# A change to a kernel

A Trainium2 kernel in raw Bass. Each change is traced through the code before it is run; then its result is given, and at the end why.

## The inputs

From the reference program:

~~~python
kernel_name = 'mk_vit_tower_postln_d1_tok_img1024_r4_6b3ebd'
~~~

The reference program's inputs, by name, type and shape:

~~~text
x: float32 [16, 3, 96, 96]
L0_tok_W_lin: float32 [256, 768]
L0_tok_b_lin: float32 [256]
L0_tok_class_token: float32 [1, 1, 256]
L0_tok_position_embeddings: float32 [1, 37, 256]
L0_attn_Wq: float32 [256, 1024]
L0_attn_Wk: float32 [256, 1024]
L0_attn_Wv: float32 [256, 512]
L0_attn_Wa: float32 [256, 8]
L0_attn_Wb: float32 [256, 8]
L0_attn_Wg: float32 [256, 512]
L0_attn_Wo: float32 [512, 256]
L0_attn_A_log: float32 [8]
L0_attn_dt_bias: float32 [8]
L0_attn_conv_q: float32 [1024, 4]
L0_attn_conv_k: float32 [1024, 4]
L0_attn_conv_v: float32 [512, 4]
L0_attn_o_norm_w: float32 [64]
L0_ffn_weight_q: int8 [256, 256]
L0_ffn_weight_scale: float32 [256]
L0_ffn_bias: float32 [256]
~~~

## The kernel

This version passes the check below. Parts that the changes do not touch are left out, as marked.

~~~python
from contextlib import ExitStack
import numpy as np
import concourse.bass as bass
from concourse import mybir
F32 = mybir.dt.float32
BF16 = mybir.dt.bfloat16
I8 = mybir.dt.int8
I32 = mybir.dt.int32
ALU = mybir.AluOpType
ACT = mybir.ActivationFunctionType
AX = mybir.AxisListType
P = 128
NSEQ, T, TP = 16, 37, 40
SEAT = 64
NCP = NSEQ // 2
ROWS = SEAT + TP
NTOK = NSEQ * T
HSEQ = NSEQ // 2
HTOK = HSEQ * T
D = 256
DC = D // P
NF = 6
NPATCH = T - 1
HPATCH = HSEQ * NPATCH
H, KD, VD = 8, 128, 64
NPAIR = H // 2
KS = 4
BL = 10
NB = TP // BL
CW = NCP * TP
EPS_NORM2 = 1e-12
EPS_RMS = 1e-5
EPS_LN = 1e-5
EPS_Q = 1e-6
MAGIC = 12582912.0
LOWM, LOWU = BL // 2, BL // 2 - 1
LOWN = (LOWM - 1) * LOWU
HIGHN = (BL - LOWM) * (BL - 1)
NR = LOWN + HIGHN
TRI = 2 * BL
QCOL = 488
GCOL = 384
PARA = 32
XPW = KS - 1 + NSEQ * TP
NC = 5
WARM = 8
# ... lines 47 to 53 stand in the diff
C_ME = C_IDB + CW
C_MD = C_ME + TP
# ... lines 56 to 62 stand in the diff
    return 0 if n < len(GROUPS[0]) else 1
def vit_layer(nc, xT, wlin, wq, wk, wv, wg, wab, wo, pos, vecs, taps, adt, onw, consts, sels, wffn, fvec, out):
    with ExitStack() as ctx:
        def sb(name, shape, dt=F32):
            return ctx.enter_context(nc.sbuf_tensor(name, shape, dt))
        def bank2(name):
            return ctx.enter_context(nc.psum_tensor(name, [P, 2, 512], F32))
        def sem(name):
            return ctx.enter_context(nc.semaphore(name))
        x_sb = sb("x_sb", [P, 2, NF, HPATCH])
        wlin_sb = sb("wlin_sb", [P, NF, D])
        cst = sb("cst", [P, C_END])
        pos_sb = sb("pos_sb", [P, DC, T])
        vec_sb = sb("vec_sb", [P, 2, DC])
        tap_sb = sb("tap_sb", [P, NPAIR * NC * KS])
        wab_sb = sb("wab_sb", [P, DC, 2 * H])
        adt_sb = sb("adt_sb", [PARA + H, 2])
        onw_sb = sb("onw_sb", [P, 1])
        wk_sb = sb("wk_sb", [P, NPAIR, DC, 2 * KD])
        wq_sb = sb("wq_sb", [P, NPAIR, DC, 2 * KD])
        wv_sb = sb("wv_sb", [P, NPAIR, DC, 2 * VD])
        wg_sb = sb("wg_sb", [P, NPAIR, DC, 2 * VD])
        wo_sb = sb("wo_sb", [P, NPAIR, D])
        wf8 = sb("wf8", [P, DC * D // 4], I32)
        wf = sb("wf", [P, DC, D], BF16)
        fv_sb = sb("fv_sb", [P, 2, D])
        idb16 = sb("idb16", [P, P], BF16)
        hT = sb("hT", [P, DC, NTOK])
        clsp = sb("clsp", [P, DC])
        posb = sb("posb", [P, DC, NPATCH])
        ebeta = sb("ebeta", [ROWS, NCP * H])
        ebeta1 = sb("ebeta1", [ROWS, NCP * H])
        rbeta = sb("rbeta", [ROWS, NCP * H])
        beta = sb("beta", [ROWS, NCP, H])
        expA = sb("expA", [PARA + H, 1])
        negA = sb("negA", [PARA + H, 1])
        zabs, zexp, zln, zpos, zsp = [sb(n, [PARA + H, HTOK]) for n in ("zabs", "zexp", "zln", "zpos", "zsp")]
        alpha = sb("alpha", [PARA + H, CW])
        rest = [sb(f"rest{j}", [PARA + H, CW]) for j in range(2)]
        mid = sb("mid", [PARA + H, CW], BF16)
        parts = sb("parts", [ROWS, 2, CW], BF16)
        sel32 = sb("sel32", [ROWS, H * ROWS])
        sel = sb("sel", [ROWS, H * ROWS], BF16)
        xp = [sb(f"xp{c}", [P, XPW]) for c in range(NC)]
        conv = [sb(f"conv{c}", [P, NTOK]) for c in range(NC)]
# ... lines 108 to 110 left out
        gateT = sb("gateT", [P, NPAIR, NTOK])
        dec = [sb(f"dec{h}", [ROWS, CW]) for h in range(2)]
        E = [[sb(f"E{p}{h}", [ROWS, NCP, 2, TP]) for h in range(2)] for p in range(2)]
        xgd = sb("xgd", [ROWS, 2 * NCP, BL])
        xgc = sb("xgc", [ROWS, 2 * NCP, BL])
        n2r = sb("n2r", [ROWS, 2 * NCP])
        n2 = sb("n2", [ROWS, 2 * NCP])
        rk2 = sb("rk2", [ROWS, 2 * NCP])
        cs = sb("cs", [ROWS, 2 * NCP])
        kn = [sb(f"kn{p}", [ROWS, 2 * NCP]) for p in range(2)]
        eq = sb("eq", [ROWS, 2, 2, NCP])
        half_c = sb("half_c", [ROWS, 2 * NCP])
        mhalf_c = sb("mhalf_c", [P, NCP])
        spr = [sb(f"spr{h}", [ROWS, NCP, NR]) for h in range(2)]
        tri = sb("tri", [ROWS, 2, NCP, BL])
        tric = sb("tric", [ROWS, 2, NCP, BL])
        tmp = sb("tmp", [ROWS, 2, NCP, BL])
        T0 = [sb(f"T0{h}", [ROWS, NCP, TP]) for h in range(2)]
        Zm = [sb(f"Zm{h}", [ROWS, NCP, TP]) for h in range(2)]
        Pm = [sb(f"Pm{h}", [ROWS, NCP, TP]) for h in range(2)]
        R = sb("R", [ROWS, NCP, 2, VD])
        W = [sb(f"W{h}", [ROWS, NCP, TP]) for h in range(2)]
        osb = [sb(f"osb{h}", [ROWS, NCP, VD]) for h in range(2)]
        osq = [sb(f"osq{h}", [ROWS, NCP, VD]) for h in range(2)]
        osum = [sb(f"osum{h}", [ROWS, NCP]) for h in range(2)]
        omean = [sb(f"omean{h}", [ROWS, NCP]) for h in range(2)]
        onrm = [sb(f"onrm{h}", [ROWS, NCP]) for h in range(2)]
        ogn = sb("ogn", [ROWS, NCP, 2, VD])
        OT = sb("OT", [P, NPAIR, NTOK])
        def tiles_in(flat, j=0):
            return flat[:, j * NT * D:(j + 1) * NT * D].rearrange("p (n d) -> p n d", d=D)
        h1, h1b = [tiles_in(x_sb[:, :, :, :].rearrange("p a f n -> p (a f n)"), j) for j in range(2)]
        hr = tiles_in(wlin_sb[:, :, :].rearrange("p f n -> p (f n)"))
        f2, x2 = [tiles_in(KQ[h][:, :, :, :].rearrange("p n x t -> p (n x t)")) for h in range(2)]
        hq = sb("hq", [P, NT, D], BF16)
        hqT = sb("hqT", [P, NT, DC, P], BF16)
        res = sb("res", [P, NT, D])
        st1 = sb("st1", [P, NT, 6])
        mv1 = sb("mv1", [P, NT, 2])
        rs1 = sb("rs1", [P, NT])
        amax = sb("amax", [P, NT])
        qs = sb("qs", [P, NT])
# ... lines 153 to 164 stand in the diff
        mask_d = cst[0:ROWS, C_MD:C_MD + TP]
        place = cst[0:ROWS, C_LOC:C_LOC + BL]
        def own_mask(b, r):
            return cst[r, C_DB + b * TP:C_DB + (b + 1) * TP]
        PA, PS, PR, PY = bank2("PA"), bank2("PS"), bank2("PR"), bank2("PY")
        PSN = PS[:, :, :].rearrange("p b n -> p (b n)").rearrange("p (n c) -> p n c", c=P)
        PYN = PY[:, :, :].rearrange("p b n -> p (b n)").rearrange("p (n c) -> p n c", c=P)
        SC = (PSN, PYN)
        XG = PR[0:ROWS, :, GCOL:GCOL + NCP * BL].rearrange("p h (n m) -> p h n m", m=BL)
        HOME = (PS, PY)
        PAN = PA[:, :, :].rearrange("p b n -> p (b n)").rearrange("p (n c) -> p n c", c=P)
        PX = [(PR[:, 0, :], PR[:, 1, :], PS[:, 0, :])[n // 2][0:rows_of(n), (n % 2) * D:(n % 2 + 1) * D] for n in range(NT)]
        PF = [(PY[:, 0, :], PY[:, 1, :], PS[:, 1, :])[n // 2][0:rows_of(n), (n % 2) * D:(n % 2 + 1) * D] for n in range(NT)]
        PQT = [PA[:, group_of(n), :].bitcast(BF16)[:, (n % 3) * DC * P:(n % 3 + 1) * DC * P]
               .rearrange("p (c t) -> p c t", c=DC)[:, :, 0:rows_of(n)] for n in range(NT)]
# ... lines 180 to 189 stand in the diff
        zeroed = sem("zeroed")
        warm_zeroed = sem("warm_zeroed")
        patch_done = sem("patch_done")
        h_step = sem("h_step")
        beta_done = sem("beta_done")
        alphaz_done = sem("alphaz_done")
        beta_act = sem("beta_act")
        alpha_act = sem("alpha_act")
        alpha_dve = sem("alpha_dve")
        beta_dve = sem("beta_dve")
        parts_step = sem("parts_step")
        proj_done = [sem(f"proj_done{c}") for c in range(NC)]
        xp_copied = [sem(f"xp_copied{c}") for c in range(NC)]
        gate_done = [sem(f"gate_done{x}") for x in range(2)]
        gate_silu = [sem(f"gate_silu{x}") for x in range(2)]
        conv0_made = [sem(f"conv0_made{c}") for c in range(NC)]
        conv_tap = [sem(f"conv_tap{c}") for c in range(NC)]
        silu_done = [sem(f"silu_done{c}") for c in range(NC)]
        sq_done = [sem(f"sq_done{h}") for h in range(2)]
        qnorm_done = [sem(f"qnorm_done{h}") for h in range(2)]
        eq_made = sem("eq_made")
        vtrans_done = [sem(f"vtrans_done{x}") for x in range(2)]
        r_made = [sem(f"r_made{x}") for x in range(2)]
        spread_a_done = [sem(f"spread_a_done{h}") for h in range(2)]
        decay_scanned = [sem(f"decay_scanned{h}") for h in range(2)]
        scores_done = [sem(f"scores_done{h}") for h in range(2)]
        e_made = [sem(f"e_made{h}") for h in range(2)]
        gather_done = [sem(f"gather_done{h}") for h in range(2)]
        blk_step = sem("blk_step")
        kn_made = sem("kn_made")
        xgc_made = sem("xgc_made")
        spread_made = [sem(f"spread_made{h}") for h in range(2)]
        rep_done = [sem(f"rep_done{h}") for h in range(2)]
        tri_step = sem("tri_step")
        t0_made = [sem(f"t0_made{h}") for h in range(2)]
        z_done = [sem(f"z_done{h}") for h in range(2)]
        p_done = [sem(f"p_done{h}") for h in range(2)]
        round_done = [sem(f"round_done{h}") for h in range(2)]
        z_masked = [sem(f"z_masked{h}") for h in range(2)]
        p_copied = [sem(f"p_copied{h}") for h in range(2)]
        o_done = [sem(f"o_done{h}") for h in range(2)]
        w_made = [sem(f"w_made{h}") for h in range(2)]
        osb_made = [sem(f"osb_made{h}") for h in range(2)]
        osq_made = [sem(f"osq_made{h}") for h in range(2)]
        o_step = [sem(f"o_step{h}") for h in range(2)]
        onrm_made = [sem(f"onrm_made{h}") for h in range(2)]
        ogn_made = [sem(f"ogn_made{h}") for h in range(2)]
        otrans_done = [sem(f"otrans_done{x}") for x in range(2)]
        ot_made = sem("ot_made")
        wo_ready = sem("wo_ready")
        ffn_weights_made = sem("ffn_weights_made")
# ... lines 241 to 246 stand in the diff
        q_step = [sem(f"q_step{g}") for g in range(2)]
        hr_made = sem("hr_made")
        hq_made = sem("hq_made")
        qT_done = sem("qT_done")
        hqT_made = sem("hqT_made")
        ffn_done = sem("ffn_done")
        scaled_made = sem("scaled_made")
        x2_made = [sem(f"x2_made{g}") for g in range(2)]
        ln2_step = [sem(f"ln2_step{g}") for g in range(2)]
        rs2_made = sem("rs2_made")
        nmr_made = sem("nmr_made")
        res_made = sem("res_made")
        late_res_made = sem("late_res_made")
        stored = sem("stored")
        block = ctx.enter_context(nc.Block())
        @block.sync
        def _(sp):
            for j in range(NF):
                sp.dma_start(x_sb[:, 0, j, :], xT[0, j]).then_inc(patch_loaded[j], 16)
                sp.dma_start(wlin_sb[:, j, :], wlin[j]).then_inc(patch_loaded[j], 16)
# ... lines 267 to 279 stand in the diff
            sp.dma_start(onw_sb[:, :], onw).then_inc(tail_loaded, 16)
            n0 = len(GROUPS[0])
            sp.wait_ge(res_made, n0)
            sp.dma_start(out[0:n0 * P, :].rearrange("(n p) d -> p n d", p=P), res[:, 0:n0, :]).then_inc(stored, 16)
            sp.wait_ge(late_res_made, 1)
            sp.dma_start(out[3 * P:4 * P, :], res[:, 3, :]).then_inc(stored, 16)
            sp.wait_ge(late_res_made, 2)
            sp.dma_start(out[4 * P:NTOK, :], res[0:TAIL, 4, :]).then_inc(stored, 16)
            sp.wait_ge(stored, 16 * 3)
        @block.gpsimd
        def _(gp):
            for c in range(NC):
                gp.memset(xp[c][:, :], 0.0).then_inc(zeroed, 1)
            gp.memset(alpha[:, :], 0.0).then_inc(zeroed, 1)
            gp.memset(parts[:, :, :], 0.0).then_inc(zeroed, 1)
            for h in range(2):
                gp.memset(KQ[h][:, :, :, T:], 0.0).then_inc(zeroed, 1)
                gp.memset(qsq[h][:, :, T:], 0.0).then_inc(zeroed, 1)
            gp.memset(vT[:, :].rearrange("p (n s) -> p n s", s=SEAT)[:, :, T:], 0.0).then_inc(zeroed, 1)
# ... lines 299 to 304 stand in the diff
            gp.wait_ge(cst_loaded, 16)
            gp.wait_ge(zeroed, ZEROED)
            def k_norm(v):
                gp.wait_ge(blk_step, 5 * v + 3)
                if v > 1:
                    gp.wait_ge(r_made[0], v - 1)
                    gp.wait_ge(r_made[1], v - 1)
                gp.tensor_tensor(kn[v % 2][:, :], n2[:, :], half_c[:, :], ALU.pow).then_inc(kn_made, 1)
            def o_scale(h, u):
                gp.wait_ge(o_step[h], 2 * u + 2)
                if u > 0:
                    gp.wait_ge(ogn_made[h], u)
                gp.tensor_tensor(onrm[h][:, :], omean[h][:, :], mhalf_c[0:ROWS, :], ALU.pow).then_inc(onrm_made[h], 1)
            def o_normed(h, u):
                gp.wait_ge(onrm_made[h], u + 1)
                gp.wait_ge(osb_made[h], u + 1)
                if u > 0:
                    gp.wait_ge(otrans_done[0], u)
                    gp.wait_ge(otrans_done[1], u)
                gp.tensor_tensor(ogn[:, :, h, :], osb[h][:, :, :], onrm[h][:, :].unsqueeze(2).broadcast_to([ROWS, NCP, VD]),
                                 ALU.mult).then_inc(ogn_made[h], 1)
            k_norm(0)
            k_norm(1)
            o_scale(1, 0)
            o_normed(1, 0)
            o_scale(0, 0)
            o_normed(0, 0)
            k_norm(2)
            k_norm(3)
            o_scale(0, 1)
            o_scale(1, 1)
            o_normed(0, 1)
            o_normed(1, 1)
            o_scale(0, 2)
            o_scale(1, 2)
            o_normed(0, 2)
            o_normed(1, 2)
            o_scale(0, 3)
            o_scale(1, 3)
# ... lines 344 to 354 stand in the diff
                gp.tensor_tensor(h1b[0:r, n, :], h1[0:r, n, :], fv_sb[0:r, 1, :], ALU.add).then_inc(h1b_made, 1)
            def residual(n):
# ... lines 357 to 370 stand in the diff
            act.dma_start(vec_sb[:, :, :], vecs).then_inc(small_loaded, 16)
            act.dma_start(wab_sb[:, :, :], wab).then_inc(small_loaded, 16)
            act.dma_start(adt_sb[:, :], adt).then_inc(small_loaded, 16)
            act.dma_start(tap_sb[:, :], taps).then_inc(small_loaded, 16)
            def copy_xp(c, half, w):
                if w > 0:
                    act.wait_ge(conv_tap[c], 3 * w)
                dst = xp[c][:, KS - 1:XPW].rearrange("p (n t) -> p n t", t=TP)
                act.wait_ge(proj_done[c], 2 * w + half + 1)
                act.activation(dst[:, half * HSEQ:(half + 1) * HSEQ, 0:T],
                               PA[:, half, 0:HTOK].rearrange("p (n t) -> p n t", t=T),
                               ACT.Copy).then_inc(xp_copied[c], 1)
            def tap0(c, w):
                act.wait_ge(xp_copied[c], 2 * w + 2)
                if w > 0:
                    act.wait_ge(silu_done[c], w)
                j = (w * NC + c) * KS
                act.activation(conv[c][:, :].rearrange("p (n t) -> p n t", t=T),
                               xp[c][:, 0:NSEQ * TP].rearrange("p (n t) -> p n t", t=TP)[:, :, 0:T], ACT.Copy,
                               scale=tap_sb[:, j:j + 1]).then_inc(conv0_made[c], 1)
            def silu(c, w):
                act.wait_ge(conv_tap[c], 3 * w + 3)
                src = conv[c][:, :].rearrange("p (n t) -> p n t", t=T)
                if c < 4:
                    if w > 0:
                        act.wait_ge(scores_done[c // 2], w)
                    dst = KQ[c // 2][:, :, c % 2, 0:T]
                else:
                    if w > 0:
                        act.wait_ge(vtrans_done[0], w)
                        act.wait_ge(vtrans_done[1], w)
                    dst = vT[:, :].rearrange("p (n s) -> p n s", s=SEAT)[:, :, 0:T]
                act.activation(dst, src, ACT.Silu).then_inc(silu_done[c], 1)
            def square_q(h, v):
                act.wait_ge(silu_done[2 * h + 1], v + 1)
                if v > 0:
                    act.wait_ge(qnorm_done[h], v)
                act.activation(qsq[h][:, :, 0:T], KQ[h][:, :, 1, 0:T], ACT.Square).then_inc(sq_done[h], 1)
            def gate(half, p):
                act.wait_ge(gate_done[half], p + 1)
                act.activation(gateT[:, p, half * HTOK:(half + 1) * HTOK], PA[:, half, 0:HTOK],
                               ACT.Silu).then_inc(gate_silu[half], 1)
            def copy_p(h, u):
# ... lines 414 to 416 left out
                act.activation(Pm[h][:, :, :].rearrange("p n t -> p (n t)"), HOME[h][0:ROWS, 1, 0:NCP * TP],
                               ACT.Copy).then_inc(p_copied[h], 1)
# ... lines 419 to 423 left out
            def copy_o(h, u):
# ... lines 425 to 427 left out
                act.activation(osb[h][:, :, :].rearrange("p n v -> p (n v)"), HOME[h][0:ROWS, 1, :], ACT.Copy).then_inc(osb_made[h], 1)
            def softplus_abs():
                act.wait_ge(alphaz_done, 1)
                act.activation(zabs[:, :], PY[0:PARA + H, 0, 0:HTOK], ACT.Abs, bias=adt_sb[:, 1:2]).then_inc(alpha_act, 1)
            def softplus_log():
# ... lines 433 to 435 left out
                act.activation(zln[:, :], zexp[:, :], ACT.Ln, bias=1.0).then_inc(alpha_act, 1)
# ... lines 437 to 446 left out
            act.wait_ge(zeroed, ZEROED)
# ... lines 448 to 528 left out
            copy_xp(3, 1, 3)
            tap0(3, 3)
            tap0(2, 3)
            copy_xp(4, 0, 2)
            copy_xp(4, 1, 2)
            tap0(4, 2)
            copy_p(0, 1)
            silu(1, 3)
            copy_p(1, 1)
            copy_xp(4, 0, 3)
            silu(4, 2)
            copy_xp(4, 1, 3)
            gate(1, 0)
            tap0(4, 3)
            gate(0, 0)
            square_o(1, 1)
            square_o(0, 1)
            gate(1, 1)
            silu(3, 3)
            copy_o(1, 1)
            square_q(0, 3)
            gate(1, 2)
            copy_o(0, 1)
            silu(2, 3)
            copy_p(1, 2)
            gate(0, 1)
            silu(0, 3)
            square_q(1, 3)
            copy_p(0, 2)
            gate(0, 2)
            silu(4, 3)
            square_o(1, 2)
            copy_o(1, 2)
            square_o(0, 2)
            copy_o(0, 2)
            copy_p(1, 3)
            copy_p(0, 3)
            gate(1, 3)
            square_o(0, 3)
            copy_o(0, 3)
            square_o(1, 3)
            copy_o(1, 3)
            gate(0, 3)
            def norm1(n):
                act.wait_ge(nm1_made, group_of(n) + 1)
# ... lines 574 to 605 stand in the diff
            dve.wait_ge(small_loaded, 16 * 5)
            for m in range(DC):
                dve.tensor_scalar(posb[:, m, :], pos_sb[:, m, 1:T], vec_sb[:, 0, m:m + 1], None, ALU.add).then_inc(h_step, 1)
            dve.tensor_tensor(clsp[:, :], vec_sb[:, 1, :], pos_sb[:, :, 0], ALU.add).then_inc(h_step, 1)
            dve.wait_ge(zeroed, ZEROED)
            dve.wait_ge(h_step, 3)
            hv = hT[:, :, :].rearrange("p c (n t) -> p c n t", t=T)
            for m in range(DC):
                dve.tensor_copy(hv[:, m, :, 0], clsp[:, m:m + 1].broadcast_to([P, NSEQ])).then_inc(h_step, 1)
            for half in range(2):
                for m in range(DC):
                    dve.wait_ge(patch_done, half * DC + m + 1)
                    src = (PA, PS)[m][:, half, 0:HPATCH].rearrange("p (n t) -> p n t", t=NPATCH)
                    dve.tensor_tensor(hv[:, m, half * HSEQ:(half + 1) * HSEQ, 1:T], src,
                                      posb[:, m:m + 1, :].broadcast_to([P, HSEQ, NPATCH]),
                                      ALU.add).then_inc(h_step, 1)
            def tap(c, j, w):
                if j == 1:
                    dve.wait_ge(conv0_made[c], w + 1)
                else:
                    dve.wait_ge(conv_tap[c], 3 * w + j - 1)
                i = (w * NC + c) * KS + j
                y_c = conv[c][:, :].rearrange("p (n t) -> p n t", t=T)
                dve.scalar_tensor_tensor(y_c, xp[c][:, j:j + NSEQ * TP].rearrange("p (n t) -> p n t", t=TP)[:, :, 0:T],
                                         tap_sb[:, i:i + 1], y_c, ALU.mult, ALU.add).then_inc(conv_tap[c], 1)
            def softplus_max():
                dve.wait_ge(alpha_act, 2)
                dve.tensor_scalar(zpos[:, :], PY[0:PARA + H, 0, 0:HTOK], adt_sb[:, 1:2], 0.0, ALU.add, ALU.max).then_inc(alpha_dve, 1)
            def softplus_sum():
                dve.wait_ge(alpha_act, 4)
                dve.wait_ge(alpha_dve, 2)
                dve.tensor_tensor(zsp[:, :], zln[:, :], zpos[:, :], ALU.add).then_inc(alpha_dve, 1)
            def make_beta():
                dve.wait_ge(beta_act, 1)
                dve.tensor_scalar(ebeta1[:, :], ebeta[:, :], 1.0, None, ALU.add).then_inc(beta_dve, 1)
                dve.wait_ge(beta_dve, 1)
                dve.reciprocal(rbeta[:, :], ebeta1[:, :]).then_inc(beta_dve, 1)
                dve.wait_ge(beta_dve, 2)
                dve.tensor_scalar(beta[:, :, :].rearrange("p n h -> p (n h)"), rbeta[:, :], 2.0, None, ALU.mult).then_inc(beta_dve, 1)
            def split_alpha():
                dve.wait_ge(sel_loaded, 16)
                dve.tensor_copy(sel[:, :], sel32[:, :]).then_inc(parts_step, 1)
                dve.wait_ge(alpha_act, 5)
# ... lines 649 to 651 left out
                dve.tensor_tensor(rest[0][:, :], alpha[:, :], parts[0:n, 0, :], ALU.subtract).then_inc(parts_step, 1)
# ... lines 653 to 656 left out
                dve.tensor_tensor(rest[1][:, :], rest[0][:, :], mid[:, :], ALU.subtract).then_inc(parts_step, 1)
                dve.wait_ge(parts_step, 6)
                dve.tensor_copy(parts[0:n, 1, :], rest[1][:, :]).then_inc(parts_step, 1)
            def scan(h, v):
# ... lines 661 to 665 left out
                dve.tensor_tensor_scan(dec[h][:, :], PR[0:ROWS, h, 0:CW], idb, 0.0,
                                       ALU.mult, ALU.add).then_inc(decay_scanned[h], 1)
# ... lines 668 to 677 left out
            def block_scales(v):
# ... lines 679 to 685 left out
                dve.tensor_reduce(n2r[:, :], xgd[:, :, :], AX.X, ALU.add).then_inc(blk_step, 1)
# ... lines 687 to 690 left out
            def scaled_block(v):
                b = 5 * v
                dve.wait_ge(blk_step, b + 3)
                dve.reciprocal(rk2[:, :], n2[:, :]).then_inc(blk_step, 1)
# ... lines 695 to 737 left out
            def sub_difference(m, v):
                dve.wait_ge(tri_step, v * TRI + 2 * (BL - m))
                dve.tensor_tensor(tri[:, :, :, 0:m], tri[:, :, :, 0:m], tmp[:, :, :, 0:m], ALU.subtract).then_inc(tri_step, 1)
# ... lines 741 to 754 left out
            def rhs(half, v):
# ... lines 756 to 760 left out
                n = slice(half * NCP // 2, (half + 1) * NCP // 2)
# ... lines 762 to 770 left out
            def w_round(h, j, u):
# ... lines 772 to 775 left out
                dve.tensor_tensor(W[h][:, :, :], Pm[h][:, :, :],
                                  HOME[h][0:ROWS, 0, 0:NCP * TP].rearrange("p (n t) -> p n t", t=TP),
                                  ALU.subtract).then_inc(w_made[h], 1)
            def o_norm(h, u):
# ... lines 780 to 782 left out
                dve.tensor_reduce(osum[h][:, :], osq[h][:, :, :], AX.X, ALU.add).then_inc(o_step[h], 1)
                dve.wait_ge(o_step[h], 2 * u + 1)
                dve.wait_ge(eq_made, u + 1)
                dve.scalar_tensor_tensor(omean[h][:, :], osum[h][:, :], 1.0 / VD, eq[:, u % 2, h, :],
                                         ALU.mult, ALU.add).then_inc(o_step[h], 1)
# ... lines 788 to 1008 left out
            sub_difference(6, 3)
            sub_product(5, 3)
            sub_difference(5, 3)
            w_round(0, 2, 2)
            sub_product(4, 3)
            gated(0)
            sub_difference(4, 3)
            w_round(1, 2, 2)
            sub_product(3, 3)
            sub_difference(3, 3)
            sub_product(2, 3)
            sub_difference(2, 3)
            sub_product(1, 3)
            sub_difference(1, 3)
            sub_end(3)
            expand(1, 3)
            expand(0, 3)
            q_norm(3)
            o_norm(0, 2)
            rhs(1, 3)
            z_masked_out(1, 3)
            z_masked_out(0, 3)
            w_round(0, 0, 3)
            rhs(0, 3)
            w_round(1, 0, 3)
            o_norm(1, 2)
            w_round(0, 1, 3)
            gated(1)
            w_round(1, 1, 3)
            w_round(0, 2, 3)
            ffn_weights()
            w_round(1, 2, 3)
            o_norm(0, 3)
            o_norm(1, 3)
            gated(2)
            gated(3)
            def bank_full(n):
                return min(n // 2 * 2 + 2, NT)
            def moments(g, norm, step):
                st, mv = ((st1, mv1), (st2, mv2))[norm]
                k = len(GROUPS[g])
                t = slice(GROUPS[g][0], GROUPS[g][-1] + 1)
                for i, n in enumerate(GROUPS[g]):
# ... lines 1052 to 1069 stand in the diff
                    r = rows_of(n)
                    dve.wait_ge(h1_made, n + 1)
                    dve.tensor_reduce(amax[0:r, n:n + 1], h1[0:r, n, :], AX.X, ALU.max, apply_absolute_value=True).then_inc(q_step[g], 1)
                dve.wait_ge(q_step[g], len(GROUPS[g]))
                dve.tensor_scalar(qs[:, t], amax[:, t], EPS_Q, 1.0 / 127.0, ALU.max, ALU.mult).then_inc(q_step[g], 1)
                dve.wait_ge(q_step[g], len(GROUPS[g]) + 1)
                dve.reciprocal(rqs[:, t], qs[:, t]).then_inc(q_step[g], 1)
            def clip(g):
                for n in GROUPS[g]:
                    dve.wait_ge(qT_done, GROUPS[g][-1] + 1)
                    dve.tensor_scalar(hqT[:, n, :, 0:rows_of(n)], PQT[n], -128.0, 127.0, ALU.max, ALU.min).then_inc(hqT_made, 1)
            def scaled(g):
                for n in GROUPS[g]:
                    r = rows_of(n)
                    dve.wait_ge(ffn_done, min(bank_full(n), GROUPS[g][-1] + 1))
                    dve.scalar_tensor_tensor(f2[0:r, n, :], PF[n], qs[0:r, n:n + 1], fv_sb[0:r, 0, :],
                                             ALU.mult, ALU.mult).then_inc(scaled_made, 1)
            def residuals():
                for n in GROUPS[1]:
                    r = rows_of(n)
                    dve.wait_ge(scaled_made, n + 1)
                    dve.wait_ge(h1b_made, n + 1)
                    dve.tensor_tensor(x2[0:r, n, :], f2[0:r, n, :], h1b[0:r, n, :], ALU.add).then_inc(x2_made[1], 1)
            def stats2(g):
                for i, n in enumerate(GROUPS[g]):
                    r = rows_of(n)
                    dve.wait_ge(x2_made[g], i + 1)
                    dve.bn_stats(st2[0:r, n, :], x2[0:r, n, :]).then_inc(ln2_step[g], 1)
                moments(g, 1, ln2_step)
            def late_norm2():
                dve.wait_ge(rs2_made, 2)
                for n in GROUPS[1]:
                    r = rows_of(n)
# ... lines 1103 to 1121 stand in the diff
            pe.wait_ge(warm_zeroed, 1)
            for i in range(WARM):
                pe.matmul((PY, PR, PS, PA)[i // 2][:, i % 2, :], warm[:, 0:P], warm[:, :], start=True, stop=True)
            for half in range(2):
                for j in range(NF):
                    if half == 0:
                        pe.wait_ge(patch_loaded[j], 32)
                    else:
                        pe.wait_ge(late_patch_loaded[j], 16)
                    for m in range(DC):
                        mm = pe.matmul((PA, PS)[m][:, half, 0:HPATCH], wlin_sb[:, j, m * P:(m + 1) * P],
                                       x_sb[:, half, j, :], start=(j == 0), stop=(j == NF - 1))
                        if j == NF - 1:
                            mm.then_inc(patch_done, 1)
            read = {}
            def take(bank, sem, value):
                if bank in read:
                    pe.wait_ge(*read[bank])
                read[bank] = (sem, value)
# ... lines 1141 to 1154 stand in the diff
                                   hT[:, k, half * HTOK:(half + 1) * HTOK], start=(k == 0), stop=(k == DC - 1))
                mm.then_inc(gate_done[half], 1)
            def alpha_of():
                for par in range(2):
                    for c in range(DC):
                        mm = pe.matmul(PY[par * PARA:par * PARA + H, 0, 0:HTOK], wab_sb[:, c, 0:H],
                                       hT[:, c, :].rearrange("p (n x t) -> p n x t", x=2, t=T)[:, :, par, :],
                                       start=(c == 0), stop=(c == DC - 1))
                mm.then_inc(alphaz_done, 1)
            def beta_of():
                for n in range(NCP):
                    for s in range(2):
                        for c in range(DC):
                            at = (2 * n + s) * T
                            mm = pe.matmul(PR[s * SEAT:s * SEAT + T, 0, n * H:(n + 1) * H], hT[:, c, at:at + T], wab_sb[:, c, H:2 * H],
                                           start=(c == 0), stop=(c == DC - 1))
                mm.then_inc(beta_done, 1)
            def spread_alpha(h, v):
                if v > 0:
                    pe.wait_ge(parts_step, 7)
                    pe.wait_ge(tri_step, v * TRI - 2)
                    pe.wait_ge(eq_made, v)
                else:
                    pe.wait_ge(cst_loaded, 16)
                    pe.wait_ge(sel_loaded, 16)
                    pe.wait_ge(alpha_act, 5)
                    pe.wait_ge(beta_act, 1)
                at = (2 * v + h) * ROWS
                if v == 0:
                    n = PARA + H
                    mm = pe.matmul(PR[0:ROWS, h, 0:CW], sel32[0:n, at:at + ROWS], alpha[:, :], start=True, stop=True)
                else:
                    for j in range(2):
                        mm = pe.matmul(PR[0:ROWS, h, 0:CW], sel[:, at:at + ROWS], parts[:, j, :], start=(j == 0), stop=(j == 1))
                mm.then_inc(spread_a_done[h], 1)
            def scores(h, v):
                pe.wait_ge(silu_done[2 * h], v + 1)
                pe.wait_ge(silu_done[2 * h + 1], v + 1)
                if v == 0:
                    pe.wait_ge(alpha_dve, 2)
                take(("home", h, 0), e_made[h], v + 1)
                take(("home", h, 1), e_made[h], v + 1)
# ... lines 1197 to 1209 left out
            def replicate(h, v):
                pe.wait_ge(spread_made[h], 2 * v + 2)
                for s in range(2):
                    r = slice(s * SEAT, s * SEAT + TP)
# ... lines 1214 to 1222 left out
            def gather(h, v):
                pe.wait_ge(e_made[h], v + 1)
                for b in range(NB):
                    for s in range(2):
                        r = slice(s * SEAT, s * SEAT + TP)
# ... lines 1228 to 1230 left out
            def z_product(h, u):
                pe.wait_ge(t0_made[h], u + 1)
                take(("home", h, 0), z_masked[h], u + 1)
                for n in range(NCP):
                    for s in range(2):
                        r = slice(s * SEAT, s * SEAT + TP)
# ... lines 1237 to 1239 left out
            def p_product(h, u):
                pe.wait_ge(t0_made[h], u + 1)
                take(("home", h, 1), p_copied[h], u + 1)
                for n in range(NCP):
                    for s in range(2):
                        r = slice(s * SEAT, s * SEAT + TP)
# ... lines 1246 to 1248 left out
            def inverse_round(h, j, u):
# ... lines 1250 to 1256 left out
                for n in range(NCP):
                    for s in range(2):
                        r = slice(s * SEAT, s * SEAT + TP)
                        mm = pe.matmul(HOME[h][r, 0, n * TP:(n + 1) * TP], Zm[h][r, n, :], moving[r, n, :], start=True, stop=True)
                mm.then_inc(round_done[h], 1)
            def output(h, u):
# ... lines 1263 to 1266 left out
                for n in range(NCP):
                    for s in range(2):
                        r = slice(s * SEAT, s * SEAT + TP)
# ... lines 1270 to 1278 left out
            def first_out(n):
                t = slice(n * P, n * P + rows_of(n))
                pe.wait_ge(wo_ready, 1)
                pe.wait_ge(ot_made, 2)
                pe.wait_ge(tri_step, NPAIR * TRI - 2)
                pe.wait_ge(eq_made, NPAIR)
                if n == NT - 1:
                    pe.wait_ge(w_made[0], 3 * NPAIR)
# ... lines 1287 to 1290 left out
            def third_out(n):
                t = slice(n * P, n * P + rows_of(n))
                pe.wait_ge(ot_made, 3)
                pe.matmul(PX[n], OT[:, 2, t], wo_sb[:, 2, :], start=False, stop=False)
            def last_out(n):
                t = slice(n * P, n * P + rows_of(n))
                pe.wait_ge(ot_made, 4)
                pe.matmul(PX[n], OT[:, 3, t], wo_sb[:, 3, :], start=False, stop=(n % 2 == 1 or n == NT - 1)).then_inc(x1_done, 1)
# ... lines 1299 to 1470 left out
            def q_trans(n):
                r = rows_of(n)
                pe.wait_ge(hq_made, n + 1)
                for c in range(DC):
                    mm = pe.transpose(PQT[n][:, c, :], hq[0:r, n, c * P:(c + 1) * P], idb16[0:r, 0:r])
                mm.then_inc(qT_done, 1)
            def ffn(n):
# ... lines 1478 to 1480 left out
                for c in range(DC):
                    mm = pe.matmul(PF[n], hqT[:, n, c, 0:rows_of(n)], wf[:, c, :], start=(c == 0), stop=(c == DC - 1))
                mm.then_inc(ffn_done, 1)
            pe.wait_ge(ffn_weights_made, 2)
            for g in range(2):
                for n in GROUPS[g]:
                    q_trans(n)
                for n in GROUPS[g]:
# ... lines 1489 to 1512 left out
def by_pair(w, width):
    return w.reshape(DC, P, NPAIR, width).transpose(2, 1, 0, 3)
def kernel(**inputs):
# ... lines 1516 to 1523 left out
    ck = g("attn_conv_k").reshape(NPAIR, 2, KD, KS)
    cq = g("attn_conv_q").reshape(NPAIR, 2, KD, KS)
    cv = g("attn_conv_v").reshape(NPAIR, 2 * VD, KS)
# ... lines 1527 to 1531 left out
    arrays = {
        "xT": x, "wlin": wlin,
        "wq": by_pair(g("attn_Wq"), 2 * KD), "wk": by_pair(g("attn_Wk"), 2 * KD),
        "wv": by_pair(g("attn_Wv"), 2 * VD), "wg": by_pair(g("attn_Wg"), 2 * VD), "wab": wab,
        "wo": g("attn_Wo").reshape(NPAIR, P, D).transpose(1, 0, 2), "pos": pos, "vecs": vecs,
# ... lines 1537 to 1550 left out
~~~

## The check

Each version is built for the chip and then run in the instruction-level simulator with its race detector on. The run must end, and the outputs must be finite and agree with the reference within bounds. A version can fail by a data race, a semaphore race, a deadlock, NaN or inf, wrong values, a read of memory that it has not written, or a refusal by the build. The simulator fills memory that was never written with NaN and refuses most reads of bytes that still belong to an earlier tile. The race detector takes semaphore waits and drains, with what follows from them, as order. Queue order serves between TensorE's matmuls and transposes, except in the row-tile case below; on another engine it does not order a compute instruction's write after an earlier compute instruction's read, whatever the distance. It also counts as data races, when nothing orders them, two engines on one PSUM bank and 32-partition quadrant, reads included; two matmuls from different row tiles of one tiling mode into one bank and quadrant; and two Pool instructions in which different Q7 cores both read or both write the same 16 partitions, the cores being counted from each operand's start partition. A wait on an engine's compute instruction covers its earlier compute instructions. Most reads of SBUF or PSUM bytes last written under another tensor's name are refused, padding included.

## Change 1, to the kernel above

~~~diff
--- before.py
+++ after.py
@@ -47,7 +47,6 @@
 NT = 5
 TAIL = NTOK - (NT - 1) * P
 GROUPS = ((0, 1, 2), (3, 4))
-LN_STEPS = tuple(2 * len(g) + 1 for g in GROUPS)
 Q_STEPS = tuple(len(g) + 2 for g in GROUPS)
 C_ID = 0
 C_IDB = C_ID + P
@@ -56,7 +55,7 @@
 C_LOC = C_MD + TP
 C_DB = C_LOC + BL
 C_END = C_DB + NB * TP
-ZEROED = NC + 2 + 4 + 1 + 6
+ZEROED = NC + 2 + 4 + 1 + 7
 def rows_of(n):
     return P if n < NT - 1 else TAIL
 def group_of(n):
@@ -153,12 +152,13 @@
         rqs = sb("rqs", [P, NT])
         st2 = sb("st2", [P, NT, 6])
         mv2 = sb("mv2", [P, NT, 2])
-        ve = sb("ve", [P, 2, NT])
         rs2 = sb("rs2", [P, NT])
         nm1 = sb("nm1", [P, NT])
         nmr = sb("nmr", [P, NT])
         warm = sb("warm", [P, 512], BF16)
         ones = sb("ones", [P, 1])
+        eps_c = sb("eps_c", [P, 1])
+        sd = sb("sd", [P, 2, NT])
         ident = cst[:, C_ID:C_ID + P]
         idb = cst[0:ROWS, C_IDB:C_IDB + CW]
         mask_e = cst[0:ROWS, C_ME:C_ME + TP]
@@ -180,10 +180,11 @@
         small_loaded = sem("small_loaded")
         cst_loaded = sem("cst_loaded")
         sel_loaded = sem("sel_loaded")
-        wk_loaded = [sem(f"wk_loaded{p}") for p in range(NPAIR)]
-        wq_loaded = [sem(f"wq_loaded{p}") for p in range(NPAIR)]
-        wv_loaded = [sem(f"wv_loaded{p}") for p in range(NPAIR)]
-        wg_loaded = [sem(f"wg_loaded{p}") for p in range(NPAIR)]
+        wk_loaded = sem("wk_loaded")
+        wq_loaded = sem("wq_loaded")
+        wv_loaded = sem("wv_loaded")
+        wg_loaded = sem("wg_loaded")
+        pair_loaded = [sem(f"pair_loaded{p}") for p in range(1, NPAIR)]
         tail_loaded = sem("tail_loaded")
         patch_loaded = [sem(f"patch_loaded{j}") for j in range(NF)]
         late_patch_loaded = [sem(f"late_patch_loaded{j}") for j in range(NF)]
@@ -241,6 +242,7 @@
         x1_done = sem("x1_done")
         ln1_step = [sem(f"ln1_step{g}") for g in range(2)]
         rs1_made = sem("rs1_made")
+        sd_made = [sem(f"sd_made{g}") for g in range(2)]
         nm1_made = sem("nm1_made")
         h1_made = sem("h1_made")
         h1b_made = sem("h1b_made")
@@ -267,13 +269,13 @@
             for j in range(NF):
                 sp.dma_start(x_sb[:, 1, j, :], xT[1, j]).then_inc(late_patch_loaded[j], 16)
             for p in range(NPAIR):
-                sp.dma_start(wk_sb[:, p, :, :], wk[p]).then_inc(wk_loaded[p], 16)
-                sp.dma_start(wq_sb[:, p, :, :], wq[p]).then_inc(wq_loaded[p], 16)
-                sp.dma_start(wv_sb[:, p, :, :], wv[p]).then_inc(wv_loaded[p], 16)
+                sp.dma_start(wk_sb[:, p, :, :], wk[p]).then_inc(pair_loaded[p - 1] if p else wk_loaded, 16)
+                sp.dma_start(wq_sb[:, p, :, :], wq[p]).then_inc(pair_loaded[p - 1] if p else wq_loaded, 16)
+                sp.dma_start(wv_sb[:, p, :, :], wv[p]).then_inc(pair_loaded[p - 1] if p else wv_loaded, 16)
                 if p == 0:
                     sp.dma_start(cst[:, :], consts).then_inc(cst_loaded, 16)
                     sp.dma_start(sel32[:, :], sels).then_inc(sel_loaded, 16)
-                sp.dma_start(wg_sb[:, p, :, :], wg[p]).then_inc(wg_loaded[p], 16)
+                sp.dma_start(wg_sb[:, p, :, :], wg[p]).then_inc(pair_loaded[p - 1] if p else wg_loaded, 16)
             sp.dma_start(wo_sb[:, :, :], wo).then_inc(tail_loaded, 16)
             sp.dma_start(wf8[:, :], wffn).then_inc(tail_loaded, 16)
             sp.dma_start(fv_sb[:, :, :], fvec.unsqueeze(0).broadcast_to([P, 2, D])).then_inc(tail_loaded, 16)
@@ -299,6 +301,7 @@
             gp.memset(half_c[:, :], 0.5).then_inc(zeroed, 1)
             gp.memset(mhalf_c[:, :], -0.5).then_inc(zeroed, 1)
             gp.memset(ones[:, :], 1.0).then_inc(zeroed, 1)
+            gp.memset(eps_c[:, :], EPS_LN).then_inc(zeroed, 1)
             gp.memset(mv1[:, :, :], 0.0).then_inc(zeroed, 1)
             gp.memset(mv2[:, :, :], 0.0).then_inc(zeroed, 1)
             gp.memset(amax[:, :], 1.0).then_inc(zeroed, 1)
@@ -344,11 +347,6 @@
             o_normed(0, 3)
             o_normed(1, 3)
             gp.wait_ge(tail_loaded, 16 * 4)
-            def deviation(g, norm):
-                step, rs, made = ((ln1_step, rs1, rs1_made), (ln2_step, rs2, rs2_made))[norm]
-                t = slice(GROUPS[g][0], GROUPS[g][-1] + 1)
-                gp.wait_ge(step[g], LN_STEPS[g])
-                gp.tensor_tensor(rs[:, t], ve[:, norm, t], mhalf_c[:, 0:len(GROUPS[g])], ALU.pow).then_inc(made, 1)
             def with_bias(n):
                 gp.wait_ge(h1_made, n + 1)
                 r = rows_of(n)
@@ -357,14 +355,10 @@
                 gp.wait_ge(scaled_made, n + 1)
                 gp.wait_ge(h1b_made, n + 1)
                 gp.tensor_tensor(x2[:, n, :], f2[:, n, :], h1b[:, n, :], ALU.add).then_inc(x2_made[0], 1)
-            deviation(0, 0)
-            deviation(1, 0)
             for n in range(NT):
                 with_bias(n)
             for n in GROUPS[0]:
                 residual(n)
-            deviation(0, 1)
-            deviation(1, 1)
         @block.scalar
         def _(act):
             act.dma_start(pos_sb[:, :, :], pos).then_inc(small_loaded, 16)
@@ -574,32 +568,31 @@
                 r = rows_of(n)
                 act.activation(h1[0:r, n, :], PX[n], ACT.Identity, bias=nm1[0:r, n:n + 1],
                                scale=rs1[0:r, n:n + 1]).then_inc(h1_made, 1)
+            def deviation(g, norm):
+                step, mv = ((ln1_step, mv1), (ln2_step, mv2))[norm]
+                t = slice(GROUPS[g][0], GROUPS[g][-1] + 1)
+                act.wait_ge(step[g], 2 * len(GROUPS[g]))
+                act.activation(sd[:, norm, t], mv[:, t, 1], ACT.Sqrt, bias=eps_c[:, 0:1]).then_inc(sd_made[g], 1)
             def rounded(n):
                 g, r = group_of(n), rows_of(n)
                 act.wait_ge(q_step[g], Q_STEPS[g])
                 act.activation(hr[0:r, n, :], h1[0:r, n, :], ACT.Copy, bias=MAGIC, scale=rqs[0:r, n:n + 1]).then_inc(hr_made, 1)
-            def integers(n):
-                r = rows_of(n)
-                act.wait_ge(hr_made, n + 1)
-                act.activation(hq[0:r, n, :], hr[0:r, n, :], ACT.Copy, bias=-MAGIC).then_inc(hq_made, 1)
             def norm2(n):
                 act.wait_ge(nmr_made, 1)
                 act.activation(res[:, n, :], x2[:, n, :], ACT.Identity, bias=nmr[:, n:n + 1],
                                scale=rs2[:, n:n + 1]).then_inc(res_made, 1)
+            deviation(0, 0)
+            for n in GROUPS[0]:
+                norm1(n)
+            deviation(1, 0)
+            for n in GROUPS[1]:
+                norm1(n)
             for n in range(NT):
-                norm1(n)
-            rounded(0)
-            rounded(1)
-            integers(0)
-            rounded(2)
-            integers(1)
-            integers(2)
-            rounded(3)
-            rounded(4)
-            integers(3)
-            integers(4)
+                rounded(n)
+            deviation(0, 1)
             for n in GROUPS[0]:
                 norm2(n)
+            deviation(1, 1)
         @block.vector
         def _(dve):
             dve.memset(warm[:, :], 0.0).then_inc(warm_zeroed, 1)
@@ -1052,18 +1045,24 @@
                     r = rows_of(n)
                     dve.wait_ge(step[g], i + 1)
                     dve.bn_aggr(mv[0:r, n, :], st[0:r, n, :]).then_inc(step[g], 1)
-                dve.wait_ge(step[g], 2 * k)
-                dve.tensor_scalar(ve[:, norm, t], mv[:, t, 1], EPS_LN, None, ALU.add).then_inc(step[g], 1)
             def stats(g):
                 for n in GROUPS[g]:
                     r = rows_of(n)
                     dve.wait_ge(x1_done, bank_full(n))
                     dve.bn_stats(st1[0:r, n, :], PX[n]).then_inc(ln1_step[g], 1)
                 moments(g, 0, ln1_step)
+            def inverted(g, norm, rs, made):
+                t = slice(GROUPS[g][0], GROUPS[g][-1] + 1)
+                dve.wait_ge(sd_made[g], norm + 1)
+                dve.reciprocal(rs[:, t], sd[:, norm, t]).then_inc(made, 1)
             def centre(g, mv, rs, nm, made, done):
                 t = slice(GROUPS[g][0], GROUPS[g][-1] + 1)
                 dve.wait_ge(made, g + 1)
                 dve.scalar_tensor_tensor(nm[:, t], mv[:, t, 0], -1.0, rs[:, t], ALU.mult, ALU.mult).then_inc(done, 1)
+            def integers(n):
+                r = rows_of(n)
+                dve.wait_ge(hr_made, n + 1)
+                dve.tensor_scalar(hq[0:r, n, :], hr[0:r, n, :], MAGIC, None, ALU.subtract).then_inc(hq_made, 1)
             def q_scale(g):
                 t = slice(GROUPS[g][0], GROUPS[g][-1] + 1)
                 for n in GROUPS[g]:
@@ -1103,19 +1102,28 @@
                     dve.tensor_scalar(res[0:r, n, :], x2[0:r, n, :], mv2[0:r, n, 0:1], rs2[0:r, n:n + 1],
                                       ALU.subtract, ALU.mult).then_inc(late_res_made, 1)
             stats(0)
+            inverted(0, 0, rs1, rs1_made)
+            centre(0, mv1, rs1, nm1, rs1_made, nm1_made)
             stats(1)
-            centre(0, mv1, rs1, nm1, rs1_made, nm1_made)
+            inverted(1, 0, rs1, rs1_made)
             centre(1, mv1, rs1, nm1, rs1_made, nm1_made)
             q_scale(0)
+            integers(0)
+            integers(1)
+            integers(2)
             q_scale(1)
             clip(0)
+            integers(3)
+            integers(4)
             scaled(0)
             clip(1)
             stats2(0)
             scaled(1)
+            inverted(0, 1, rs2, rs2_made)
+            centre(0, mv2, rs2, nmr, rs2_made, nmr_made)
             residuals()
-            centre(0, mv2, rs2, nmr, rs2_made, nmr_made)
             stats2(1)
+            inverted(1, 1, rs2, rs2_made)
             late_norm2()
         @block.tensor
         def _(pe):
@@ -1141,14 +1149,20 @@
             w_of = ((wk_sb, wk_loaded, 0), (wq_sb, wq_loaded, 0), (wk_sb, wk_loaded, 1), (wq_sb, wq_loaded, 1), (wv_sb, wv_loaded, 0))
             def project(c, half, w):
                 wt, landed, h = w_of[c]
-                pe.wait_ge(landed[w], 16)
+                if w == 0:
+                    pe.wait_ge(landed, 16)
+                else:
+                    pe.wait_ge(pair_loaded[w - 1], 64)
                 take(("PA", half), xp_copied[c], 2 * w + half + 1)
                 for k in range(DC):
                     mm = pe.matmul(PA[:, half, 0:HTOK], wt[:, w, k, h * KD:(h + 1) * KD],
                                    hT[:, k, half * HTOK:(half + 1) * HTOK], start=(k == 0), stop=(k == DC - 1))
                 mm.then_inc(proj_done[c], 1)
             def gates(half, p):
-                pe.wait_ge(wg_loaded[p], 16)
+                if p == 0:
+                    pe.wait_ge(wg_loaded, 16)
+                else:
+                    pe.wait_ge(pair_loaded[p - 1], 64)
                 take(("PA", half), gate_silu[half], p + 1)
                 for k in range(DC):
                     mm = pe.matmul(PA[:, half, 0:HTOK], wg_sb[:, p, k, :],
~~~

### Trace

1. The hunks in diff order.
 - Constants: `LN_STEPS` goes; `ZEROED` grows from 6 to 7 in its last term.
 - Buffers: `ve` goes; `eps_c` [P,1] and `sd` [P,2,NT] arrive.
 - Load semaphores: 16 per-pair semaphores become four scalars for pair 0 plus `pair_loaded[0..2]`.
 - `sd_made[g]` is added.
 - SP: weight DMAs increment the new semaphores.
 - Pool: one memset for `eps_c`; Pool's `deviation` with its four calls goes.
 - ACT: `deviation` arrives as a Sqrt; `integers` goes; the final order is rewritten.
 - DVE: the `ve` add goes; `inverted` and `integers` arrive; the order is rewritten, with `centre(0, ...)` moved ahead of `stats(1)`.
 - PE: `project` and `gates` wait on the new semaphores.

2. Zero count. One memset with `.then_inc(zeroed, 1)` is added, and `ZEROED` rises by one. ACT runs `act.wait_ge(zeroed, ZEROED)` well before the tail, so `eps_c`, and the unwritten tail rows of `mv1` and `mv2` (memset to 0.0), are defined before `deviation` reads them. On rows 80 to 127 of tile 4 the Sqrt gives sqrt(EPS_LN), which is finite, and its reciprocal is finite.

3. Loads. For p=0, `pair_loaded[p - 1] if p else wk_loaded` picks the scalar, and PE waits for 16. For p=1, four DMAs add 64 to `pair_loaded[0]`, and `project(c, half, 1)` waits for 64. For p=3 the index is 2, the last of three. Could a partial sum satisfy the wait? 64 is the whole total, so all four full increments are needed; the Trainium skill's DMA page warns that in-flight DMAs sharing a semaphore can fill an intermediate count, and no intermediate value is waited for here. This closes. The semaphore total falls by seven.

4. `deviation` on ACT. `stats(0)` makes three `bn_stats` and three `bn_aggr` increments of `ln1_step[0]`, total 6; the wait is `2 * len(GROUPS[g])` = 6. Group 1 gives 4 and waits for 4. `sd_made[0]` reaches 1 from norm 0 and 2 from norm 1, matching `dve.wait_ge(sd_made[g], norm + 1)`. `sd` is written in disjoint [norm, t] slices. Operands are SBUF fp32 with a [P,1] bias, which the Trainium skill allows for an ACTIVATE. `rs1` and `rs2` now come from DVE reciprocals; `centre` waits for `made` >= g+1, so the same-engine read has a semaphore.

5. Cycles among ACT, DVE and PE. ACT: `deviation(0,0)`, `norm1(0..2)`, `deviation(1,0)`, `norm1(3,4)`, `rounded(0..4)`, `deviation(0,1)`, `norm2(0..2)`, `deviation(1,1)`. DVE `q_scale(0)` needs `h1_made` 3, available after `centre(0)`. `integers(0)` needs `hr_made` 1, and `rounded(0)` needs `q_step[0]` = 5, which `q_scale(0)` supplies (3 + 1 + 1). `rounded(3)` needs `q_step[1]` = 4, from `q_scale(1)` after `integers(2)`, which needs only `hr_made` 3. `integers(3)` comes after `clip(0)`, which needs `qT_done` 3 and so `hq_made` 3. No cycle is found there.

6. Second norm. `stats2(0)` gives `ln2_step[0]` = 6 and releases `deviation(0,1)`; `inverted(0,1)` follows `scaled(1)`. `scaled(1)` needs PE's `ffn`, fed by `clip(1)`, which is earlier on DVE. `inverted(1,1)` follows `stats2(1)`, and ACT reaches `deviation(1,1)` after `norm2(2)`, which needs `nmr_made` 1 from a `centre` placed earlier on DVE. `late_norm2` waits for `rs2_made` 2. This closes.

7. `integers` on DVE: `tensor_scalar` of fp32 `hr` minus MAGIC into bf16 `hq`, both SBUF, the difference being a small integer held exactly in bf16. `q_trans` waits for `hq_made` n+1, still incremented in order 0 to 4.

8. The moved `centre(0, ...)`: does anything rely on its old place? Banks of `PX`: n//2 selects, so tiles 0,1 lie in PR bank 0, tiles 2,3 in PR bank 1, tile 4 in PS bank 0. Groups are (0,1,2) and (3,4), so bank PR 1 holds tile 2 of group 0 and tile 3 of group 1. ACT's `norm1(2)` runs `act.activation(h1[0:r, n, :], PX[n], ...)`, reading PR bank 1, columns 0 to 255, on 128 partitions. DVE's `stats(1)` first runs `dve.bn_stats(st1[0:r, n, :], PX[n])` with n=3, reading PR bank 1, columns 256 to 511, on the same partitions.

9. What ordered them before? `norm1(2)` waits only for `act.wait_ge(nm1_made, group_of(n) + 1)`, value 1. That increment came from `centre(0, ...)`, then queued after `stats(1)`; a wait on a DVE instruction covers its earlier ones, so the `bn_stats` of tile 3 had finished before ACT read the bank.

10. What orders them now? `nm1_made` = 1 arrives before `stats(1)` starts, so the old edge no longer covers tile 3. In the other direction, `bn_stats` of tile 3 waits for `x1_done` >= `bank_full(3)` = 4, already met by `stats(0)` at tile 2, where `bank_full(2)` = 4. No DVE wait on `h1_made` stands before it; the first is in `q_scale(0)`, later. `inverted(0,0)` waits for `sd_made[0]`, which ACT increments before `norm1(0)`. So no chain leads from `norm1(2)` to the `bn_stats` of tile 3 or back.

11. Is a pair of reads excused by disjoint columns? The Trainium skill's PSUM page says that two different engines on one bank and 32-partition quadrant at once raise a collision, ScalarE read with VectorE read included, and disjoint columns do not help. The check counts such unordered reads as a data race.

12. Other shared banks. `norm1(0)` and `norm1(1)` use PR bank 0, whose statistics are finished. Tile 4 lies in PS bank 0, and its `norm1` waits for `nm1_made` 2, after all of `stats(1)`. For `PF`, tile 3 shares PY bank 1 with tile 2; the left-out head of `ffn` presumably carries its `hqT_made` wait, and `clip(1)` follows `scaled(0)` on DVE as it did, so this change does not alter that.

13. Weighing: sums, loads, counts and queue order hold. The one fault is ACT's `norm1(2)` against DVE's `bn_stats` of tile 3 on PR bank 1, unordered on every schedule because no wait joins them. The forecast is a data race of the PSUM bank kind.

Verdict before the run: it fails with a data race (chance of passing: 4 in 100).

### Result

The version failed with a data race.

~~~text
PsumBankConflict: PSUM bank conflict (core 0): Activation READ(PR) and the earlier DVE READ(PR) both use PSUM bank 5, partitions 0-31, and nothing orders them: the earlier instruction is DVE instruction #303 and engine Activation is only synchronized with DVE instructions through #302.
Prior Instruction I-1405 : DVE BNStats wait:S[x1_done]>=4 out=[dt.float32@st1_set+18:[[30, 128], [1, 6]]] in=[dt.float32@PR_set+768:[[1024, 128], [1, 256]]]  update:S[ln1_step1]++1
Current Instruction I-566 : ACT Activation wait:S[nm1_made]>=1 out=[dt.float32@x_sb_set+512:[[3456, 128], [1, 256]]] in=[dt.float32@PR_set+512:[[1024, 128], [1, 256]], dt.float32@nm1_set+2:[[5, 128], [1, 1]], dt.float32@rs1_set+2:[[5, 128], [1, 1]], 0] func=ActivationFunctionType.Identity  update:S[h1_made]++1
~~~

## Trying a fix

Steps 8 to 10 found it: I-1405 is the tile 3 `bn_stats` at `PR_set+768`, I-566 is `norm1(2)` at `PR_set+512`, and `nm1_made` >= 1 now reaches only DVE #302. A repair must order #303; an ACT wait on `ln1_step[1]` does that and keeps the early `centre`.

~~~diff
--- before.py
+++ after.py
@@ -566,4 +566,6 @@
             def norm1(n):
                 act.wait_ge(nm1_made, group_of(n) + 1)
+                if n == GROUPS[0][-1]:
+                    act.wait_ge(ln1_step[1], 1)
                 r = rows_of(n)
                 act.activation(h1[0:r, n, :], PX[n], ACT.Identity, bias=nm1[0:r, n:n + 1],
~~~

The first increment of `ln1_step[1]` comes from the `bn_stats` of tile 3, so `norm1(2)` reads PR bank 1 after it. That `bn_stats` needs only `x1_done` 4 and the earlier `centre(0, ...)`, neither of which needs `norm1(2)`, so no cycle forms. Later increments follow the counted one on DVE. Tile 4 uses another bank. The remaining risk is a second fault that the first hid, in the reordered tail or in left-out lines. Chance of passing: 88 in 100.

The patched version passed the check.

The run confirms that the added wait closes the conflict and that no second fault shows in the simulator; the patched version was not run on a chip. It cures the fault with an edge for tile 2 alone. `norm1(2)` now starts only after the `bn_stats` of tile 3, and the early `centre(0, ...)` stays, as do the change's other parts. No other printed place needs the same wait.

## Why change 1 failed

The rule is that two engines may not touch one PSUM bank and quadrant unordered, reads and disjoint columns included; the check and the Trainium skill's PSUM page state it. Before the change, `stats(1)` stood ahead of `centre(0, ...)`, so the wait for `nm1_made` covered it.

A chip is exposed: that page measures such ScalarE and VectorE reads colliding, with error 1004 and mostly wrong data. Whether these two would overlap in time is not run.

The trace in hindsight. Steps 8 to 10 decided it: the shared PR bank, the old edge through `centre(0, ...)`, and its loss. Recounted and holding: `ln1_step` 6 and 4, `q_step` 5 and 4, `pair_loaded` 64, seven fewer semaphores, `bank_full(2)` 4. Step 12 guessed at the left-out head of `ffn` ("presumably carries its `hqT_made` wait"). The patched version keeps the new loads, the Sqrt route and DVE's `integers`, so under the simulator its pass settles the doubts of steps 2 to 7; it settles nothing about a chip.

To carry over. When a call that signals another engine is moved earlier on its queue, list the instructions it used to follow and check whether the waiter relied on them for bank order, above all where tiles of two groups share one PSUM bank.
